# A change to a kernel

A Trainium2 kernel in raw Bass. Each change is traced through the code before it is run; then its result is given, and at the end why.

## The inputs

From the reference program:

~~~python
kernel_name = 'mk_seq_postln_d1_jaxref_r4_e3fa3f'
~~~

The reference program's inputs, by name, type and shape:

~~~text
L0_attn_x: float32 [4, 1024, 256]
L0_attn_w_wave: float32 [256, 24]
L0_attn_b_wave: float32 [24]
L0_attn_w_query: float32 [256, 128]
L0_attn_b_query: float32 [128]
L0_attn_key_weight: float32 [16]
L0_attn_w_se1: float32 [256, 64]
L0_attn_b_se1: float32 [64]
L0_attn_w_se2: float32 [64, 256]
L0_attn_b_se2: float32 [256]
L0_attn_w_out: float32 [256, 256]
L0_ffn_ln1_w: float32 [256]
L0_ffn_ln1_b: float32 [256]
L0_ffn_w_qkv: float32 [256, 768]
L0_ffn_w_proj: float32 [256, 256]
L0_ffn_ln2_w: float32 [256]
L0_ffn_ln2_b: float32 [256]
L0_ffn_gate_w: float32 [256, 8]
L0_ffn_gate_b: float32 [8]
L0_ffn_w1: float32 [8, 256, 1024]
L0_ffn_w2: float32 [8, 1024, 256]
~~~

## The kernel

This version passes the check below. Parts that the changes do not touch are left out, as marked.

~~~python
import concourse.bass as bass
from concourse import mybir
from contextlib import ExitStack
F32 = mybir.dt.float32
BF16 = mybir.dt.bfloat16
I32 = mybir.dt.int32
U16 = mybir.dt.uint16
ALU = mybir.AluOpType
ACT = mybir.ActivationFunctionType
AX = mybir.AxisListType
P = 128
B, L, C = 4, 1024, 256
TOKENS = B * L
TILES = TOKENS // P
BT = L // P
KC = C // P
WH, POS, REACH = 8, 16, 16
WINDOWS = 17 * P + 4 * 2 * 16
WD = C // WH
STEPS = 2 * REACH + 1
NW = 3 * WH + WH * POS
SE = C // 4
H, DK = 16, 16
E, HID = 8, 1024
MT = TILES + E - 1
REGION = TOKENS + P
ROW = 2 * C + 4
EPS = 1e-5
class Chain:
    def __init__(self, eng, sem, base=0):
        self.eng, self.sem, self.base, self.n = eng, sem, base, 0
# ... lines 32 to 35 left out
    def wait(self, n=None):
# ... lines 37 to 40 left out
def build(nc, io, dr):
    with ExitStack() as top:
        sems = {}
        def sem(name):
            assert name not in sems
            sems[name] = top.enter_context(nc.semaphore(name))
            return sems[name]
        def sb(ctx, name, shape, dt=F32):
            return ctx.enter_context(nc.sbuf_tensor(name, shape, dt))
        def ps(ctx, name, shape, dt=F32):
            return ctx.enter_context(nc.psum_tensor(name, shape, dt))
        ident = sb(top, "ident", [P, P])
        identb = sb(top, "identb", [P, P], BF16)
# ... lines 54 to 59 stand in the diff
            par["alpha"] = sb(wave, "par_alpha", [P, TILES, WH])
            par["beta"] = sb(wave, "par_beta", [P, TILES, WH])
            weights = sb(wave, "ws_A", [P, WH // 2, WINDOWS])
# ... lines 63 to 69 stand in the diff
        w_in = sem("experts_in")
        first_in = sb(top, "first_y", [P, 4, C]), sb(top, "first_y0", [P, 4, C])
        first_loaded = sem("pg_y_in"), [sem(f"pg_y0_in{i}") for i in range(2)]
        yn, y_out = [sb(top, f"at_yn{i}", [P, 8, 2, 2 * DK]) for i in range(2)], [sem(f"at_y_out{i}") for i in range(2)]
# ... lines 74 to 80 stand in the diff
        expert, at = sb(top, "expert", [1, MT], I32), sb(top, "tile_row", [1, MT], I32)
        row, row_in = [sb(top, f"ex_row{i}", [P, ROW]) for i in range(8)], [sem(f"ex_row_in{i}") for i in range(8)]
# ... lines 83 to 89 stand in the diff
    zeroed, made = sem("ident_zeroed"), sem("ident_made")
    with nc.Block() as block:
        @block.gpsimd
        def _(pool):
            nc.gpsimd.memset(ident[:], 0.0).then_inc(zeroed, 1)
# ... lines 95 to 101 left out
class Grid:
    NK = REACH + 1
    FAR = 100
    def __init__(self, sb, weights):
        words = weights[:].rearrange("p h n -> p (h n)")
        self.steps = sb("grid_steps", [P, STEPS])
        self.ks = sb("grid_ks", [P, self.NK], BF16)
        self.far = sb("grid_far", [P, self.NK], BF16)
        self.spread = words[:, 0:1024].rearrange("p (n k) -> p n k", k=REACH)
        self.tanhs = words[:, 1024:1792].rearrange("p (t n h) -> p t n h", n=3, h=WH)
        self.qk = words[:, 1792:2048].rearrange("p (t h) -> p t h", h=WH)
def project_waves(nc, sem, sb, ps, io, ident, lpos, grid):
    xb = [sb(f"pw_x{i}", [P, BT, C]) for i in range(2)]
# ... lines 115 to 117 left out
    bias = sb("pw_bias", [P, NW])
# ... lines 119 to 123 left out
    w_in, x_in = sem("wave_w_in"), [sem(f"wave_x_in{i}") for i in range(2)]
    turned, evac, mm = sem("wave_x_turned"), sem("wave_xT_ready"), sem("wave_projected")
    made = sem("grid_made")
    biased, silued, tanhed, qprod, qkd = (sem("wave_" + n) for n in ("biased", "silued", "tanhed", "qk_products", "qk_summed"))
# ... lines 128 to 130 left out
    def row(a, n):
        return a.rearrange("(o n) -> o n", o=1).to_broadcast([P, n])
    with nc.Block() as block:
# ... lines 134 to 159 left out
        def _(a):
# ... lines 161 to 171 left out
            for b in range(B):
# ... lines 173 to 180 left out
                at = tanhs[:, b * BT:(b + 1) * BT, :, :]
# ... lines 182 to 185 left out
        def _(pe):
# ... lines 187 to 196 left out
            for b in range(B):
# ... lines 198 to 207 left out
                last.then_inc(mm, 1)
        @block.vector
        def _(dve):
            def evacuate(b):
                dve.wait_ge(turned, b + 1)
                if b >= 2:
                    dve.wait_ge(mm, b - 1)
                nc.vector.tensor_copy(xT[b % 2][:, 0, :], pT[:, 0, :]).then_inc(evac, 1)
            evacuate(0)
            dve.wait_ge(w_in, 5 * 16)
            for b in range(B):
                if b + 1 < B:
                    evacuate(b + 1)
                dve.wait_ge(mm, b + 1)
                if b:
                    dve.wait_ge(silued, b)
                nc.vector.tensor_tensor(pre[:].rearrange("p (s t) n -> p s t n", t=2), pW3,
                                        bias[:].unsqueeze(1).unsqueeze(1).to_broadcast([P, BT // 2, 2, NW]),
                                        ALU.add).then_inc(biased, 1)
                dve.wait_ge(silued, b + 1)
                nc.vector.tensor_tensor(prod[:].rearrange("p t (h d) -> p (t h) d", h=WH),
                                        act[:, :, 3 * WH:NW].rearrange("p t (h d) -> p t h d", h=WH),
                                        kw[:].unsqueeze(1).to_broadcast([P, BT * WH, POS]).rearrange("p (t h) d -> p t h d", h=WH),
                                        ALU.mult).then_inc(qprod, 1)
                dve.wait_ge(qprod, b + 1)
# ... lines 233 to 239 stand in the diff
    G = 4
    QUAD = WH // 2
# ... lines 242 to 247 left out
    WTOT = sum(width[0])
    assert WTOT == sum(width[1]) == WINDOWS
    slots = [[(j, r) for j in range(BT) for r in range(G) if j in near(g, r)] for g in range(2)]
    NS = len(slots[0])
# ... lines 252 to 254 left out
    NCH = 3
    UCH = NCH * (1 + WH)
    WMAX = max(map(max, width))
    RING = 3
    KSTEPS, KSTEP0 = 3, 6
    FULL0, FREE0, READY0, MM0, OUT0, ROUNDED0 = 2 * UCH, RING, WH * G, 2, 2, 2
    XLOADS = 16 * (1 + 2 * WH)
    assert UCH % RING == 0
    def chunk(h, c):
        n = NS + (G if h is None or h % QUAD == QUAD - 1 else 0)
        return range(n * c // NCH, n * (c + 1) // NCH)
    def home(h, s):
# ... lines 267 to 292 stand in the diff
        GL = LANES // GROUPS
        hold = [t[:].rearrange("p s l -> p (s l)") for t in AT]
# ... lines 295 to 306 left out
        slope, top = (am[:, :, w, :].rearrange("p g (h t) -> p g h t", t=TILES) for w in range(2))
# ... lines 308 to 326 left out
        with nc.Block() as block, nc.allow_non_contiguous_dma(reason="per-channel vectors"):
            @block.sync
            def _(sp):
                def load_x(b):
                    if b >= 2:
                        sp.wait_ge(mm, MM0 + (b - 1) * 4)
                    sp.dma_start(xb[b % 2][:], x[b]).then_inc(x_in[b % 2], 16)
                    for h in range(WH):
                        p = h % QUAD * 2 * EDGE
                        of_head = x[b, :, :, h * WD:(h + 1) * WD]
                        sp.dma_start(xe[b % 2][p:p + EDGE, NEAR + 1:BT, h, :], of_head[P - EDGE:P, 0:BT - NEAR - 1, :]).then_inc(x_in[b % 2], 16)
                        sp.dma_start(xe[b % 2][p + EDGE:p + 2 * EDGE, 0:BT - NEAR - 1, h, :], of_head[0:EDGE, NEAR + 1:BT, :]).then_inc(x_in[b % 2], 16)
# ... lines 339 to 344 stand in the diff
                for dst, src in later:
                    sp.dma_start(dst, src).then_inc(later_in, 16)
                store(0, 0)
                for i in range(B - 1):
                    store(i * 2, 1)
                    store(i * 2 + 1, 0)
                    store(i * 2 + 1, 1)
                    if i + 2 < B:
# ... lines 353 to 362 stand in the diff
                nc.gpsimd.iota(rows[:, EDGE:EDGE + L], pattern=[[1, L]], base=0, channel_multiplier=0,
                               allow_small_or_imprecise_dtypes=True).then_inc(rows_made, 1)
                nc.gpsimd.memset(rows[:, 0:EDGE], OUTSIDE).then_inc(rows_made, 1)
                nc.gpsimd.memset(rows[:, EDGE + L:2 * EDGE + L], OUTSIDE).then_inc(rows_made, 1)
                for e in xe:
# ... lines 368 to 371 left out
                def unit(n, g):
                    pool.wait_ge(full, FULL0 + (n - 1) * UCH + NCH)
                    for r in range(G):
                        pool.wait_ge(kstep, KSTEP0 + (n * G + r + 1) * KSTEPS)
                        nc.gpsimd.tensor_tensor(HE[:, r, :, :, :], edges(HB[:], [0, QUAD], g, r), none, ALU.add).then_inc(hit_edge, 1)
                    for q in range(2):
                        pool.wait_ge(full, FULL0 + (n - 1) * UCH + NCH * (1 + QUAD * (q + 1)))
                        for r in range(G):
                            pool.wait_ge(ready, READY0 + (n * WH + QUAD * q + QUAD - 1) * G + r + 1)
                            nc.gpsimd.tensor_tensor(AE[q][:, r, :, :, :], edges(A[:], [WTOT, QUAD], g, r), none, ALU.add).then_inc(edge, 1)
# ... lines 382 to 387 left out
            def _(a):
                a.sem_inc(ready, READY0)
                a.sem_inc(acc_out, OUT0)
                def locate(n, g, r):
                    t = slice(n * G + r, n * G + r + 1)
                    a.wait_ge(rounded, n * G + r + 1)
                    nc.scalar.activation(raw[r % 2][:, 0:width[g][r]], mrows(g, r), ACT.Identity,
                                         bias=par["mid"][:, t], scale=par["invf"][:, t]).then_inc(raw_ready, 1)
                def place(n, g, r):
                    w, t = width[g][r], slice(n * G + r, n * G + r + 1)
                    a.wait_ge(rounded, ROUNDED0 + n * G + r + 1)
                    nc.scalar.activation(pos[r % 2][:, 0:w], step[r % 2][:, 0:w], ACT.Identity,
                                         bias=par["lpos"][:, t], scale=par["freq"][:, t]).then_inc(placed, 1)
                def exps(n, g, h):
# ... lines 402 to 404 left out
                    for r in range(G):
# ... lines 406 to 408 left out
                        nc.scalar.activation(A[:, h % QUAD, cols(g, r)], KB[g][:, cols(g, r)], ACT.Exp,
                                             bias=par["beta"][:, t, h], scale=par["alpha"][:, t, h]).then_inc(ready, 1)
# ... lines 411 to 436 left out
                nc.scalar.activation(P_[:, :, 0].rearrange("p (g n) -> p g n", g=GROUPS), am[:, :, 1, :], ACT.Exp, scale=-1.0).then_inc(powers, 1)
                a.wait_ge(ranges, SPACED)
                nc.scalar.activation(env, reach, ACT.Exp, scale=-1.0).then_inc(powers, 1)
# ... lines 440 to 456 left out
                for i in range(B - 1):
                    unit(i * 2 + 1, 1, False, False)
# ... lines 459 to 464 stand in the diff
                v = nc.vector
                dve.sem_inc(free, FREE0)
# ... lines 467 to 469 left out
                def steps(n, g, r, link):
                    w, k = width[g][r], n * G + r
                    t, u = slice(n * G + r, n * G + r + 1), r % 2
                    if link == 0:
                        dve.wait_ge(raw_ready, k + 1)
                        v.tensor_scalar(step[u][:, 0:w], raw[u][:, 0:w], MAGIC, MAGIC, ALU.add, ALU.subtract).then_inc(whole, 1)
# ... lines 476 to 482 left out
                    elif link == LATER:
                        dve.wait_ge(placed, k + 1)
                        v.scalar_tensor_tensor(out=pos[u][:, 0:w], in0=pos[u][:, 0:w], scalar=par["phase"][:, t],
                                               in1=mrows(g, r), op0=ALU.add, op1=ALU.subtract).then_inc(kstep, 1)
                    elif link == LATER + 1:
                        dve.wait_ge(kstep, KSTEP0 + k * KSTEPS + 1)
                        dve.wait_ge(full, FULL0 + (n - 1) * UCH + NCH)
# ... lines 490 to 571 left out
                v.tensor_tensor(top, top, m2, ALU.max).then_inc(ranges, 1)
                v.tensor_tensor(reach, over(gain, NK), along(grid.ks), ALU.mult).then_inc(ranges, 1)
# ... lines 574 to 583 left out
                v.tensor_tensor(lanes(par["alpha"][:]), slope, heads(gain), ALU.subtract)
                dve.wait_ge(powers, LOGGED)
                v.scalar_tensor_tensor(out=lanes(par["beta"][:]), in0=top, scalar=-1.0, in1=lnD,
                                       op0=ALU.mult, op1=ALU.subtract).then_inc(ranges, 1)
                unit(0, 0, True, False)
                for i in range(B - 1):
# ... lines 590 to 595 stand in the diff
                pe.sem_inc(mm, MM0)
                def turn(n, g, h, c):
                    if c == 0 and h is None:
                        pe.wait_ge(kstep, KSTEP0 + (n + 1) * G * KSTEPS)
                    elif c == 0:
                        pe.wait_ge(ready, READY0 + (n * WH + h + 1) * G)
                    q = (c if h is None else NCH * (1 + h) + c)
                    pe.wait_ge(free, n * UCH + q + 1)
# ... lines 604 to 609 left out
                    for s in m:
                        to = slice((s - m[0]) * P, (s - m[0] + 1) * P)
                        if s < NS:
                            j, r = slots[g][s]
                            at = off[g][r] + EDGE + (j - near(g, r)[0]) * P
# ... lines 615 to 623 left out
                def products(n, g, hq, i):
                    at = n // 2 % 2
                    order = [j for j in range(BT) if any(jj == j for jj, _ in slots[g])]
                    if i == 0:
                        pe.wait_ge(free, FREE0 + n * UCH + NCH * (1 + QUAD * (hq + 1)))
                        pe.wait_ge(acc_out, OUT0 + (n - 1) * 2 + hq + 1)
                        for r in range(G):
                            for h4 in range(QUAD):
                                nc.tensor.matmul(acc[hq][h4 * WD:(h4 + 1) * WD, r * P:(r + 1) * P],
                                                 xe[at][:, G * g + r, QUAD * hq + h4, :],
                                                 AT[hq][:, home(QUAD - 1, NS + r), :], start=(r == 0), stop=False)
                        return
                    j = order[i - 1]
                    rs = [r for jj, r in slots[g] if jj == j]
                    s = slots[g].index((j, rs[0]))
                    for h4 in range(QUAD):
                        h = QUAD * hq + h4
                        last = nc.tensor.matmul(acc[hq][h4 * WD:(h4 + 1) * WD, rs[0] * P:(rs[-1] + 1) * P],
                                                xb[at][:, j, h * WD:(h + 1) * WD],
                                                AT[hq][:, home(h, s):home(h, s) + len(rs), :],
                                                start=False, stop=(i == len(order)))
                    if i == len(order):
                        last.then_inc(mm, 1)
                NJ = 1 + G + NEAR
                AT0, AT1 = (18, 19, 21, 22, 24, 25, 26), (5, 7, 8, 10, 11, 13, 14)
                assert NCH * 5 + RING <= AT0[0] and RING <= AT1[0] and len(AT0) == len(AT1) == NJ
                def unit(n, g, first, last):
                    for q in range(UCH):
# ... lines 652 to 654 left out
                        if q in AT0:
                            if q == AT0[0] and g == 0:
                                pe.wait_ge(x_in[n // 2 % 2], XLOADS * (n // 4 + 1))
# ... lines 658 to 672 left out
                for j in range(GROUPS):
                    pe.wait_ge(ranges, weighed(j))
                    for k in range(NK):
                        last = nc.tensor.matmul(acc[1][:, j * GL:(j + 1) * GL], ident[:], X[:, k, j * GL:(j + 1) * GL],
# ... lines 677 to 679 left out
                unit(0, 0, True, False)
                for i in range(B - 1):
# ... lines 682 to 689 stand in the diff
    FULL = ROWS + 3
    RING = 4
# ... lines 692 to 698 left out
def attention_buffers(sem, sb):
# ... lines 700 to 709 left out
    a.one_rows, a.red, a.mxmm, a.topped, a.topT, a.split, a.rows_in = (sem("at_" + n) for n in (
        "ones", "reduced", "maxima", "top", "topT", "top_split", "top_rows"))
    return a
def gate_weights(sb, io):
    wse1, wse2, wout = sb("gp_wse1", [P, KC, SE]), sb("gp_wse2", [2 * SE, KC, P]), sb("gp_wout", [P, KC, C])
    wqkv, bse1, bse2 = sb("gp_wqkv", [P, KC, 3 * C]), sb("gp_bse1", [2 * SE, 1]), sb("gp_bse2", [P, KC])
    ln_w, ln_b = sb("gp_lnw", [P, KC]), sb("gp_lnb", [P, KC])
    loads = [(wse1[:], io["L0_attn_w_se1"].rearrange("(k p) n -> p k n", p=P)),
             (wse2[0:SE], io["L0_attn_w_se2"].rearrange("s (k p) -> s k p", p=P)),
             (wse2[SE:], io["L0_attn_w_se2"].rearrange("s (k p) -> s k p", p=P)),
             (wout[:], io["L0_attn_w_out"].rearrange("(k p) n -> p k n", p=P)),
             (wqkv[:], io["L0_ffn_w_qkv"].rearrange("(k p) n -> p k n", p=P)),
             (bse1[0:SE], io["L0_attn_b_se1"].rearrange("(s o) -> s o", o=1)),
             (bse1[SE:], io["L0_attn_b_se1"].rearrange("(s o) -> s o", o=1)),
             (bse2[:], io["L0_attn_b_se2"].rearrange("(k p) -> p k", p=P)),
# ... lines 725 to 741 stand in the diff
    seen, warm = sb("gp_seen", [P, 1]), sb("gp_warm", [P, 1])
    ve, rs, vn, rs2 = (sb("gp_" + n, [P, T]) for n in ("ve", "rs", "vn", "rs2"))
    zT = sb("gp_zT", [P, KC, N])
    rest = [sb(f"gp_rest{i}", [P, N]) for i in range(4)]
    split = [sb(f"gp_split{i}", [P, 3, N], BF16) for i in range(4)]
    vb = sb("gp_v", [P, T, H, 2 * DK])
    pA, pO, pM = ps("gp_pA", [P, KC, N]), ps("gp_pO", [P, T, C]), ps("gp_pM", [P, N])
    p1, pE = pA[:, 0, 0:HALF], pO[:].rearrange("p (h k) c -> p h k c", k=KC)
    negT = pM[0:att.PIECES, 0:P]
    LATE = [pM[:], pO[:, 0:2, :].rearrange("p t c -> p (t c)"), pO[:, 2:4, :].rearrange("p t c -> p (t c)")]
# ... lines 752 to 759 stand in the diff
    y_out, v_out, s_out = att.y0_out, att.v_out, att.split_out
    INV = 6
    oT_d = dr["outT"].rearrange("(k p) n -> p k n", p=P)
    x_d = io["L0_attn_x"].rearrange("b l c -> (b l) c")
    WAITS = 16 * (len(weights) + 2)
    def tokens(d, i):
        return d[bass.ds(i * N, N), :].rearrange("(t p) c -> p t c", p=P)
    def ahead(eng, chunk):
        chunk(0, None, True)
        chunk(1, 0, True)
        for i in range(2, CHUNKS - 1):
            chunk(i, i - 1, True)
        chunk(CHUNKS - 1, CHUNKS - 2, False)
    with nc.Block() as block, nc.allow_non_contiguous_dma(reason="per-channel vectors"):
# ... lines 774 to 785 stand in the diff
                sp.dma_start(dst.rearrange("s (k p) n -> k p s n", p=P)[q % 2, :, :, bass.ds(c * N, N)],
                             split[q][:]).then_inc(s_out[q], 16)
            def store_v(c):
                sp.wait_ge(vd, c * 2 + 2)
                sp.dma_start(tokens(dr["v"], c), vb[:].rearrange("p t h d -> p t (h d)")).then_inc(v_out, 16)
            def load_scores(u):
# ... lines 792 to 797 left out
                for n, (pq, pk) in enumerate(att.STACK):
                    rows = slice(n * DK, (n + 1) * DK)
                    sp.dma_start(att.qst[u][rows, :, :], part(dr["qs"], pq)).then_inc(att.ld[u], 16)
                    sp.dma_start(att.kst[u][rows, :, :], part(dr["ks"], pk)).then_inc(att.ld[u], 16)
                sp.dma_start(att.vst[u][:].rearrange("p t h d -> p t (h d)"),
                             dr["v"][0:L, u * (4 * DK):(u + 1) * (4 * DK)].rearrange("(t p) n -> p t n", p=P)).then_inc(att.v_in[u], 16)
            def chunk(i, prev):
# ... lines 805 to 811 left out
                if i + 2 < CHUNKS:
                    load_sums(i + 2)
                sp.wait_ge(y0d, i * T + T)
                sp.dma_start(tokens(dr["y0"], i), y0[:]).then_inc(y_out, 16)
# ... lines 816 to 825 stand in the diff
                chunk(i, i - 1)
            sp.wait_ge(att.split, att.TOPS)
            for n in range(3):
                sp.dma_start(att.qst[0][att.ROWS + n:att.ROWS + n + 1, :, :].rearrange("o h (t n) -> o (h t) n", t=BT),
                             att.top3[0][:, n, :]).then_inc(att.rows_in, 16)
            for q in range(4):
                store_split(CHUNKS - 1, q)
# ... lines 833 to 844 stand in the diff
                for k in range(KC):
                    a.wait_ge(se2, i * EXCITES + EXCITES)
                    nc.scalar.activation(th[:, k, :].rearrange("p (h n) -> p h n", h=2), pE[:, :, k, :], ACT.Tanh, bias=hb2[:, k:k + 1], scale=0.5).then_inc(tanhed, 1)
            def output(i):
                a.wait_ge(outed, i + 1)
                a.wait_ge(added, i)
                nc.scalar.activation(so[:], pO[:], ACT.Silu, scale=0.5).then_inc(silu3, 1)
            def z(i):
                a.wait_ge(turned, i + 1)
                for k in range(KC):
                    nc.scalar.activation(zT[:, k, :], pA[:, k, :], ACT.Identity, bias=ln_b[:, k:k + 1],
                                         scale=ln_w[:, k:k + 1]).then_inc(zd, 1)
            def top(c, q):
                a.wait_ge(part, c * PARTS + q + 1)
                a.wait_ge(s_out[q], c * 16)
                a.activation(split[q][:, 0, :], pQ[q % 3][:], ACT.Copy, scale=DK ** -0.5 if q < 2 else 1.0).then_inc(hi, 1)
                a.wait_ge(left, c * 4 + q + 1)
                a.activation(split[q][:, 1, :], rest[q][:], ACT.Copy).then_inc(midd, 1)
            def values(c, q):
                a.wait_ge(part, c * PARTS + q + 1)
                a.wait_ge(v_out, c * 16)
                a.copy(vb[:, 2 * (q - 4):2 * (q - 4) + 2, :, 0:DK],
                       pQ[q % 3][:].rearrange("p (t h d) -> p t h d", t=2, h=H)).then_inc(vd, 1)
            def chunk(i, prev, more):
                output(i)
                if prev is not None:
                    top(prev, 0)
                if more:
                    gate_in(i + 1)
                if prev is not None:
                    top(prev, 1)
                    top(prev, 2)
                if more:
                    gate_out(i + 1)
                if prev is not None:
                    top(prev, 3)
# ... lines 881 to 888 stand in the diff
            for q in range(4, 6):
                values(CHUNKS - 1, q)
            nc.scalar.activation(warm[:], hb2[:, 0:1], ACT.Exp)
# ... lines 892 to 899 stand in the diff
                    dve.wait_ge(lo, (c - 1) * 4 + q + 1)
                v.scalar_tensor_tensor(out=rest[q][:], in0=pQ[q % 3][:], scalar=DK ** -0.5 if q < 2 else 1.0,
# ... lines 902 to 904 left out
                v.tensor_tensor(split[q][:, 2, :], rest[q][:], split[q][:, 1, :], ALU.subtract).then_inc(lo, 1)
            def gate_sums(i):
# ... lines 907 to 913 stand in the diff
                w, m = n // att.MAXIMA, n % att.MAXIMA
                dve.wait_ge(att.mxmm, n + 1)
# ... lines 916 to 929 left out
                v.tensor_tensor(t[:, 2, :], att.tail[:], t[:, 1, :], ALU.subtract).then_inc(att.split, 1)
            def chunk(i, prev, more):
# ... lines 932 to 938 stand in the diff
                dve.wait_ge(stats, i * T + T)
                v.tensor_copy(seen[:], st[:, T - 1, 0:1]).then_inc(waited, 1)
                for t in range(T):
# ... lines 942 to 949 left out
                if i:
                    dve.wait_ge(y_out, i * 16)
# ... lines 952 to 956 left out
                for t in range(T):
                    dve.wait_ge(y0d, i * T + t + 1)
# ... lines 959 to 964 left out
                if more:
                    gate_sums(i + 1)
                peaks(i, 6, 7)
                if prev is not None:
                    remain(prev, 3)
# ... lines 970 to 976 stand in the diff
            split_tops()
            peak(att.MAXIMA)
            peak(att.MAXIMA + 1)
            for q in range(4):
                remain(CHUNKS - 1, q)
# ... lines 982 to 984 left out
            low(CHUNKS - 1, 3)
# ... lines 986 to 988 left out
        def _(pool):
            g = nc.gpsimd
            g.memset(eps[:], EPS).then_inc(ones, 1)
            g.memset(power[:], -0.5).then_inc(ones, 1)
            g.memset(vb[:, :, :, DK:2 * DK], 1.0).then_inc(ones, 1)
            pool.wait_ge(ones, 3)
            for k in att.kst:
                g.memset(k[att.ROWS:att.FULL, :, :], 1.0).then_inc(att.one_rows, 1)
            pool.wait_ge(att.one_rows, att.RING)
            def chunk(i):
                c = Chain(pool, inv, i * INV)
                pool.wait_ge(aggred, i * T + T)
                pool.wait_ge(n1d, i * T)
# ... lines 1002 to 1010 left out
        def _(pe):
            pe.wait_ge(w_in, WAITS)
            def parts(c, q):
# ... lines 1014 to 1023 left out
                else:
                    for t in range(2):
                        for k in range(KC):
                            tile = 2 * (q - 4) + t
                            last = nc.tensor.matmul(pQ[q % 3][:, t * C:(t + 1) * C], zT[:, k, tile * P:(tile + 1) * P],
                                                    wqkv[:, k, 2 * C:3 * C], start=(k == 0), stop=(k == KC - 1))
                last.then_inc(part, 1)
            def squeeze(i):
                pe.wait_ge(o_in, i * 16 + 16)
                if i:
                    pe.wait_ge(silu1, i)
                if i >= 2:
                    pe.wait_ge(zd, (i - 1) * KC)
                for k in range(KC):
                    for h in range(2):
                        last = nc.tensor.matmul(pA[h * SE:(h + 1) * SE, 0, 0:HALF], wse1[:, k, :],
                                                oT[:, bass.ds(i % 2, 1), k, h * HALF:(h + 1) * HALF], start=(k == 0), stop=(k == KC - 1))
                last.then_inc(se1, 1)
            def excite(i):
                pe.wait_ge(silu1, i + 1)
                if i:
                    pe.wait_ge(silu3, i)
                for k in range(KC):
                    for h in range(2):
                        nc.tensor.matmul(pE[:, h, k, :], wse2[h * SE:(h + 1) * SE, k, :],
                                         s1[h * SE:(h + 1) * SE, :], start=True, stop=True).then_inc(se2, 1)
            def peak(n):
# ... lines 1051 to 1054 left out
                if w:
                    pe.wait_ge(silu3, CHUNKS)
# ... lines 1057 to 1067 left out
            def chunk(i, prev, more):
# ... lines 1069 to 1077 left out
                last.then_inc(outed, 1)
# ... lines 1079 to 1095 left out
                pe.wait_ge(silu1, i + 2 if more else i + 1)
                for t in range(T):
                    pe.wait_ge(n1d, i * T + t + 1)
# ... lines 1099 to 1106 stand in the diff
            nc.tensor.transpose(negT, att.top_[:], ident[:]).then_inc(att.topT, 1)
# ... lines 1108 to 1110 left out
            for q in range(PARTS):
                parts(CHUNKS - 1, q)
# ... lines 1113 to 1115 left out
def attention(nc, sem, sb, ps, io, dr, ident, w2, w_in, later, later_in, first_in, first_loaded, yn, y_out, att):
    UNITS = B * H // 2
    STACK, ROWS, FULL, RING, LOADS = att.STACK, att.ROWS, att.FULL, att.RING, att.LOADS
    PIECES, MAXIMA, TOPS, TURN, PER = att.PIECES, att.MAXIMA, att.TOPS, att.TURN, att.PER
    HALF = L // 2
    CHUNKS = TOKENS // HALF
# ... lines 1122 to 1126 left out
    topped, topT, split, rows_in = att.topped, att.topT, att.split, att.rows_in
# ... lines 1128 to 1134 left out
    oed, oT, yd, rd = (sem("at_" + n) for n in ("acc_out", "outT", "y", "rden"))
    negT = pm[0:PIECES, 0:2, :, :].rearrange("p t h d -> p (t h d)")
    with nc.Block() as block, nc.allow_non_contiguous_dma(reason="per-channel vectors"):
# ... lines 1138 to 1287 left out
        def _(pe):
# ... lines 1289 to 1311 left out
            def values(w, u, s):
# ... lines 1313 to 1315 left out
                for p in range(2):
                    for h in range(2):
                        at = (2 * p + h) * 2 * DK
# ... lines 1319 to 1355 left out
def projection_weights(sb, io):
    wp, gw, gb = sb("pg_wproj", [P, KC, C]), sb("pg_gw", [P, KC, E]), sb("pg_gb", [P, E])
    ln_w, ln_b = sb("pg_lnw", [P, KC]), sb("pg_lnb", [P, KC])
    loads = [(wp[:], io["L0_ffn_w_proj"].rearrange("(k p) n -> p k n", p=P)),
             (gw[:], io["L0_ffn_gate_w"].rearrange("(k p) n -> p k n", p=P)),
             (gb[:], io["L0_ffn_gate_b"].rearrange("(o n) -> o n", o=1).to_broadcast([P, E])),
# ... lines 1362 to 1368 stand in the diff
    T = max(SIZES)
    N = T * P
    INV = 2
    wp, gw, gb, ln_w, ln_b = weights
    yc = first_in[0]
    y0 = [first_in[1], sb("pg_y0", [P, T, C])]
    yT, zT = sb("pg_yT", [P, KC, N]), sb("pg_zT", [P, KC, N])
    RING = 4
# ... lines 1377 to 1379 left out
    hot, lower, ones = sb("pg_hot", [P, T, E], BF16), sb("pg_lower", [P, P], BF16), sb("pg_ones", [P, P], BF16)
    back, next_, region = sb("pg_back", [P, E]), sb("pg_next", [P, E]), sb("pg_region", [P, E])
    place, mine, slotf = sb("pg_place", [P, T, E]), sb("pg_mine", [P, T, E]), sb("pg_slotf", [P, T])
    slot = sb("pg_slot", [P, TILES], I32)
    padrow, pad = sb("pg_padrow", [P, ROW]), sb("pg_pad", [1, E], I32)
    tiles, start, hop = sb("pg_tiles", [1, E]), sb("pg_start", [1, E]), sb("pg_hop", [1, E])
# ... lines 1386 to 1392 stand in the diff
    pC = ps("pg_pC", [P, T + 1, E])
    summed, numbered, hotd, counted, placed, padded, route, table = (sem("pg_" + n) for n in (
# ... lines 1395 to 1398 left out
    consts = sem("pg_consts")
    y_in, y0_in = first_loaded
    turned, yTd, outed, added, stats, waited, aggred, rooted, inv, n2d, nT, zd, gated = (sem("pg_" + n) for n in (
        "turned", "yT", "projected", "added", "stats", "waited", "aggr", "root", "rstd", "n2", "n2T", "zT", "gate"))
    ROUTE, PLACES, CONSTS, TABLE = 5, 4, 13, 14
    WAITS = 16 * len(weights)
    def tokens(d, i):
        return d[FIRST[i] * P:FIRST[i + 1] * P, :].rearrange("(t p) c -> p t c", p=P)
# ... lines 1407 to 1411 left out
    with nc.Block() as block, nc.allow_non_contiguous_dma(reason="per-channel vectors"):
        @block.sync
        def _(sp):
# ... lines 1415 to 1425 left out
            for e in range(0, E, 2):
                row = sp.value_load(pad[0:1, e:e + 1], min_val=0, max_val=E * REGION - P)
# ... lines 1428 to 1431 left out
            row = sp.value_load(at[0:1, 0:1], min_val=0, max_val=E * REGION - P)
# ... lines 1433 to 1484 left out
        def _(a):
# ... lines 1486 to 1491 left out
            def scale(i):
# ... lines 1493 to 1495 left out
                for k in range(KC):
                    a.activation(zT[:, k, 0:SIZES[i] * P], pN[:, k, 0:SIZES[i] * P], ACT.Identity, bias=ln_b[:, k:k + 1],
                                 scale=ln_w[:, k:k + 1]).then_inc(zd, 1)
# ... lines 1499 to 1504 left out
            def normalise(i):
# ... lines 1506 to 1509 left out
                for t in range(SIZES[i]):
                    a.activation(rows[i % RING][:, t, 0:C], x2[i % 2][:, t, :], ACT.Identity, bias=shift[:, t:t + 1],
                                 scale=rs[:, t:t + 1]).then_inc(n2d, 1)
# ... lines 1513 to 1696 left out
    turned, zd, up, gelu, down, added = (sem("ex_" + n) for n in ("turned", "zT", "up", "gelu", "down", "added"))
    first_turned, consts, stats, waited, aggred, inv, outd = (sem("ex_" + n) for n in ("first_turned", "consts", "stats", "waited", "aggr", "rstd", "out"))
# ... lines 1699 to 1825 left out
SCRATCH = {
# ... lines 1827 to 1838 left out
def kernel(**inputs):
# ... lines 1840 to 1843 left out
    arrays, io = {}, {}
    for name in _INS:
        a = _np.ascontiguousarray(inputs[name])
        arrays[f"in_{name}"] = a
        io[name] = nc.dram_tensor(f"in_{name}", list(a.shape), mybir.dt.from_np(a.dtype), kind="ExternalInput").ap()
    io["out"] = nc.dram_tensor("out_0", [B, L, C], F32, kind="ExternalOutput").ap()
    dr = {n: nc.dram_tensor(f"scratch_{n}", shape, dt, kind="Internal").ap() for n, (shape, dt) in SCRATCH.items()}
# ... lines 1851 to 1853 left out
~~~

## The check

Each version is built for the chip and then run in the instruction-level simulator with its race detector on. The run must end, and the outputs must be finite and agree with the reference within bounds. A version can fail by a data race, a semaphore race, a deadlock, NaN or inf, wrong values, a read of memory that it has not written, or a refusal by the build. The simulator fills memory that was never written with NaN and refuses most reads of bytes that still belong to an earlier tile.

## Change 1, to the kernel above

~~~diff
--- before.py
+++ after.py
@@ -54,6 +54,7 @@
         constants(nc, sem, ident, identb)
         gates, gate_loads = gate_weights(lambda *a: sb(top, *a), io)
         gates_in = sem("gate_weights_in")
+        opening = Opening(sem, lambda *a: sb(top, *a))
         with ExitStack() as wave:
             par = {n: sb(wave, "par_" + n, [P, TILES]) for n in ("freq", "phase", "invf", "mid", "kmin", "kmax")}
             par["lpos"] = sb(wave, "par_lpos", [P, TILES])
@@ -63,7 +64,7 @@
             grid = Grid(lambda *a: sb(wave, *a), weights)
             with ExitStack() as ctx:
                 project_waves(nc, sem, lambda *a: sb(ctx, *a), lambda *a: ps(ctx, *a), io, ident, par["lpos"], grid)
-            wave_sampling(nc, sem, sb, ps, io, dr, ident, identb, par, weights, grid, gate_loads, gates_in)
+            wave_sampling(nc, sem, sb, ps, io, dr, ident, identb, par, weights, grid, gates, gate_loads, gates_in, opening)
         projs, proj_loads = projection_weights(lambda *a: sb(top, *a), io)
         projs_in = sem("projection_weights_in")
         w2 = sb(top, "w2", [P, HID // P, E, C])
@@ -74,7 +75,7 @@
         with ExitStack() as both:
             att = attention_buffers(sem, lambda *a: sb(both, *a))
             with ExitStack() as ctx:
-                gate_and_project(nc, sem, lambda *a: sb(ctx, *a), lambda *a: ps(ctx, *a), io, dr, ident, gates, gates_in, att)
+                gate_and_project(nc, sem, lambda *a: sb(ctx, *a), lambda *a: ps(ctx, *a), io, dr, ident, gates, gates_in, opening, att)
             with ExitStack() as ctx:
                 attention(nc, sem, lambda *a: sb(ctx, *a), lambda *a: ps(ctx, *a), io, dr, ident, w2, w_in, proj_loads, projs_in,
                           first_in, first_loaded, yn, y_out, att)
@@ -83,7 +84,7 @@
         w1, w1_in = [sb(top, f"ex_w1{i}", [P, KC, HID]) for i in range(3)], [sem(f"ex_w1_in{i}") for i in range(3)]
         with ExitStack() as ctx:
             project_and_route(nc, sem, lambda *a: sb(ctx, *a), lambda *a: ps(ctx, *a), io, dr, ident, projs, projs_in, expert, at, first_in, first_loaded,
-                              [(s, 32 * (B * H // 2 // 4)) for s in y_out], row, row_in, w1, w1_in)
+                              [(s, 32 * (B * H // 2 // 4)) for s in y_out], row, row_in, w1, w1_in, opening.residuals)
         with ExitStack() as ctx:
             experts(nc, sem, lambda *a: sb(ctx, *a), lambda *a: ps(ctx, *a), io, dr, ident, w2, projs, expert, at, row, row_in, w1, w1_in)
 def constants(nc, sem, ident, identb):
@@ -233,7 +234,7 @@
                 nc.vector.reduce_sum(qk[:, b * BT:(b + 1) * BT, :], prod[:].rearrange("p t (h d) -> p t h d", h=WH),
                                      AX.X).then_inc(qkd, 1)
             dve.wait_ge(qkd, B)
-def wave_sampling(nc, sem, sb, ps, io, dr, ident, identb, par, A, grid, later, later_in):
+def wave_sampling(nc, sem, sb, ps, io, dr, ident, identb, par, A, grid, gates, later, later_in, opening):
     MAGIC = 1.5 * 2.0 ** 23
     NEAR, EDGE = 2, 16
     OUTSIDE = -1.0e6
@@ -267,26 +268,27 @@
         return h % QUAD * NS + s
     with ExitStack() as ctx:
         AT = [sb(ctx, f"ws_AT{q}", [P, HEADS, P]) for q in range(2)]
-        KB = [sb(ctx, f"ws_steps{g}", [P, WTOT], BF16) for g in range(2)]
+        KB = [opening.steps, sb(ctx, "ws_steps", [P, WTOT], BF16)]
         HB = sb(ctx, "ws_hit", [P, WTOT], BF16)
-        HT = [sb(ctx, f"ws_hitT{g}", [P, NS + G, P], BF16) for g in range(2)]
+        HT = [opening.hits, sb(ctx, "ws_hitT", [P, NS + G, P], BF16)]
         AE = [sb(ctx, f"ws_AE{q}", [P, G, QUAD, 2, EDGE]) for q in range(2)]
         HE = sb(ctx, "ws_hitE", [P, G, QUAD, 2, EDGE], BF16)
         raw, pos = ([sb(ctx, f"ws_{n}{i}", [P, WMAX]) for i in range(2)] for n in ("raw", "pos"))
         step, size = ([sb(ctx, f"ws_{n}{i}", [P, WMAX], BF16) for i in range(2)] for n in ("step", "size"))
-        xb = [sb(ctx, f"ws_x{i}", [P, BT, C]) for i in range(2)]
-        xe = [sb(ctx, f"ws_xe{i}", [P, BT, WH, WD]) for i in range(2)]
+        xb = [opening.x, sb(ctx, "ws_x", [P, BT, C])]
+        xe = [opening.xe, sb(ctx, "ws_xe", [P, BT, WH, WD])]
         zero = sb(ctx, "ws_zero", [P, 1])
         rows = sb(ctx, "ws_rows", [P, L + 2 * EDGE])
         ot = [sb(ctx, f"ws_ot{i}", [P, G * P]) for i in range(2)]
         pA = [ps(ctx, f"ws_pA{i}", [P, 8 * P]) for i in range(RING)]
         acc = [ps(ctx, f"ws_acc{i}", [P, G * P]) for i in range(2)]
+        squeezed, excited = pA[0][:, 0:opening.HALF], pA[1][:].rearrange("p (h k n) -> p h k n", h=2, k=KC)
         rows_made, xe_zero = sem("ws_rows_made"), sem("ws_xe_zero")
         x_in = [sem(f"ws_x_in{i}") for i in range(2)]
         hit_edge, edge = sem("ws_hit_edge"), sem("ws_exp_edge")
         raw_ready, whole, rounded, placed, sized, kstep = (sem("ws_" + n) for n in ("raw", "whole", "rounded", "placed", "sized", "kgen"))
         ready, full, free, mm, acc_out = (sem("ws_" + n) for n in ("exp", "chunk_full", "chunk_free", "products", "acc_out"))
-        ot_out = [sem(f"ws_ot_out{i}") for i in range(2)]
+        ot_out = opening.out_stored
         x = io["L0_attn_x"].rearrange("b (t p) c -> b p t c", p=P)
         outT = dr["outT"].rearrange("(q p) n -> q p n", p=P)
         NK, LANES, GROUPS = Grid.NK, WH * TILES, 4
@@ -339,6 +341,14 @@
                 def store(n, hq):
                     sp.wait_ge(acc_out, OUT0 + n * 2 + hq + 1)
                     sp.dma_start(outT[hq, :, n * (G * P):(n + 1) * (G * P)], ot[hq][:]).then_inc(ot_out[hq], 16)
+                def open_gate():
+                    sp.wait_ge(mm, MM0 + (2 * B - 2) * 2)
+                    for hq in range(2):
+                        sp.wait_ge(ot_out[hq], 16 * 2)
+                    for i in range(2):
+                        sp.dma_start(opening.oT[:, i, :, :], dr["outT"].rearrange("(k p) n -> p k n", p=P)[:, :, i * (G * P):(i + 1) * (G * P)]).then_inc(opening.o_in, 16)
+                    sp.wait_ge(ready, READY0 + (2 * B - 1) * (WH * G))
+                    sp.dma_start(opening.xc, io["L0_attn_x"].rearrange("b l c -> (b l) c")[0:G * P, :].rearrange("(t p) c -> p t c", p=P)).then_inc(opening.x_in, 16)
                 sp.wait_ge(xe_zero, 3)
                 load_x(0)
                 load_x(1)
@@ -353,10 +363,9 @@
                         load_x(i + 2)
                     store(i * 2 + 2, 0)
                 store(2 * B - 2, 1)
+                open_gate()
                 store(2 * B - 1, 0)
                 store(2 * B - 1, 1)
-                for hq in range(2):
-                    sp.wait_ge(ot_out[hq], 16 * 2 * B)
                 sp.wait_ge(later_in, 16 * len(later))
             @block.gpsimd
             def _(pool):
@@ -459,6 +468,14 @@
                     unit(i * 2 + 2, 0, False, False)
                 unit(2 * B - 1, 1, False, True)
                 drain(2 * B - 1, 0)
+                a.wait_ge(later_in, 16 * len(later))
+                a.wait_ge(opening.se1, 1)
+                nc.scalar.activation(opening.s1, squeezed, ACT.Silu, bias=gates[4][:, 0:1]).then_inc(opening.silu1, 1)
+                a.wait_ge(opening.half, 1)
+                a.wait_ge(opening.se2, opening.EXCITES)
+                for k in range(KC):
+                    nc.scalar.activation(opening.th[:, k, :].rearrange("p (h n) -> p h n", h=2), excited[:, :, k, :], ACT.Tanh,
+                                         bias=opening.hb2[:, k:k + 1], scale=0.5).then_inc(opening.tanhed, 1)
                 drain(2 * B - 1, 1)
             @block.vector
             def _(dve):
@@ -590,6 +607,12 @@
                     unit(i * 2 + 1, 1, False, False)
                     unit(i * 2 + 2, 0, False, False)
                 unit(2 * B - 1, 1, False, True)
+                dve.wait_ge(later_in, 16 * len(later))
+                v.tensor_scalar(opening.hb2[:], gates[5][:], 0.5, None, ALU.mult).then_inc(opening.half, 1)
+                dve.wait_ge(opening.tanhed, KC)
+                dve.wait_ge(opening.o_in, 16)
+                v.scalar_tensor_tensor(out=opening.gated, in0=opening.th, scalar=1.0, in1=opening.oT[:, 0, :, :],
+                                       op0=ALU.add, op1=ALU.mult).then_inc(opening.gate, 1)
             @block.tensor
             def _(pe):
                 pe.sem_inc(full, FULL0)
@@ -682,8 +705,41 @@
                     unit(i * 2 + 1, 1, False, False)
                     unit(i * 2 + 2, 0, False, False)
                 unit(2 * B - 1, 1, False, True)
-                for i in range(NJ):
+                pe.wait_ge(later_in, 16 * len(later))
+                pe.wait_ge(opening.o_in, 16)
+                pe.wait_ge(free, 2 * B * UCH + 1)
+                for k in range(KC):
+                    for h in range(2):
+                        last = nc.tensor.matmul(squeezed[h * SE:(h + 1) * SE, :], gates[0][:, k, :],
+                                                opening.oT[:, 0, k, h * opening.HALF:(h + 1) * opening.HALF], start=(k == 0), stop=(k == KC - 1))
+                last.then_inc(opening.se1, 1)
+                for i in range(2):
                     products(2 * B - 1, 1, 1, i)
+                pe.wait_ge(opening.silu1, 1)
+                pe.wait_ge(free, 2 * B * UCH + 2)
+                for k in range(KC):
+                    for h in range(2):
+                        nc.tensor.matmul(excited[:, h, k, :], gates[1][h * SE:(h + 1) * SE, k, :], opening.s1[h * SE:(h + 1) * SE, :],
+                                         start=True, stop=True).then_inc(opening.se2, 1)
+                for i in range(2, NJ):
+                    products(2 * B - 1, 1, 1, i)
+class Opening:
+    T = 4
+    N = T * P
+    HALF = N // 2
+    EXCITES = 2 * KC
+    def __init__(self, sem, sb):
+        x, xe, steps, hits = sb("lent_x", [P, 2048]), sb("lent_xe", [P, 2048]), sb("lent_steps", [P, WINDOWS // 2]), sb("lent_hits", [P, 21 * P // 2])
+        self.x, self.xe = x[:].rearrange("p (t c) -> p t c", t=BT), xe[:].rearrange("p (t h d) -> p t h d", t=BT, h=WH)
+        self.steps, self.hits = steps[:].bitcast(BF16), hits[:].bitcast(BF16).rearrange("p (s l) -> p s l", l=P)
+        self.oT = x[:].rearrange("p (o k n) -> p o k n", o=2, k=KC)
+        self.th, self.gated = (xe[:, i * KC * self.N:(i + 1) * KC * self.N].rearrange("p (k n) -> p k n", k=KC) for i in range(2))
+        self.xc, self.s1 = steps[:, 0:self.T * C].rearrange("p (t c) -> p t c", c=C), hits[:, 0:self.HALF]
+        self.residuals = [x[:, i * self.T * C:(i + 1) * self.T * C].rearrange("p (t c) -> p t c", c=C) for i in range(2)]
+        self.hb2 = sb("gp_hb2", [P, KC])
+        self.o_in, self.x_in, self.half = (sem("gp_" + n) for n in ("o_in", "x_in", "half_bias"))
+        self.se1, self.silu1, self.se2, self.tanhed, self.gate = (sem("gp_" + n) for n in ("se1", "silu1", "se2", "tanh", "gated"))
+        self.out_stored = [sem(f"ws_ot_out{i}") for i in range(2)]
 class Scores:
     STACK = [(0, 0), (0, 1), (1, 0), (1, 1), (0, 2), (2, 0)]
     ROWS = DK * len(STACK)
@@ -725,17 +781,12 @@
              (ln_w[:], io["L0_ffn_ln1_w"].rearrange("(k p) -> p k", p=P)),
              (ln_b[:], io["L0_ffn_ln1_b"].rearrange("(k p) -> p k", p=P))]
     return (wse1, wse2, wout, wqkv, bse1, bse2, ln_w, ln_b), loads
-def gate_and_project(nc, sem, sb, ps, io, dr, ident, weights, w_in, att):
-    T = 4
-    N = T * P
-    HALF = N // 2
-    EXCITES = 2 * KC
+def gate_and_project(nc, sem, sb, ps, io, dr, ident, weights, w_in, opening, att):
+    T, N, HALF, EXCITES = opening.T, opening.N, opening.HALF, opening.EXCITES
     CHUNKS = TOKENS // N
     PARTS = 6
     wse1, wse2, wout, wqkv, bse1, bse2, ln_w, ln_b = weights
-    hb2 = sb("gp_hb2", [P, KC])
-    oT, xc = sb("gp_oT", [P, 2, KC, N]), sb("gp_x", [P, T, C])
-    s1, th, gated = sb("gp_s1", [P, HALF]), sb("gp_th", [P, KC, N]), sb("gp_gated", [P, KC, N])
+    hb2, oT, xc, s1, th, gated = opening.hb2, opening.oT, opening.xc, opening.s1, opening.th, opening.gated
     so, res, y0, n1 = sb("gp_so", [P, T, C]), sb("gp_res", [P, T, C]), sb("gp_y0", [P, T, C]), sb("gp_n1", [P, T, C])
     st, mv = sb("gp_st", [P, T, 6]), sb("gp_mv", [P, T, 2])
     eps, power = sb("gp_eps", [P, T]), sb("gp_power", [P, T])
@@ -752,8 +803,9 @@
     AHEAD = 2
     FIRST = CHUNKS - att.MAXIMA // 8
     pQ = [ps(f"gp_pQ{i}", [P, N]) for i in range(3)]
-    o_in, x_in, ones, half = (sem("gp_" + n) for n in ("o_in", "x_in", "consts", "half_bias"))
-    se1, silu1, se2, tanhed, gate, outed, silu3 = (sem("gp_" + n) for n in ("se1", "silu1", "se2", "tanh", "gated", "wout", "silu3"))
+    o_in, x_in = opening.o_in, opening.x_in
+    se1, silu1, se2, tanhed, gate = opening.se1, opening.silu1, opening.se2, opening.tanhed, opening.gate
+    ones, outed, silu3 = (sem("gp_" + n) for n in ("consts", "wout", "silu3"))
     added, stats, aggred, inv, y0d, n1d, turned, zd = (sem("gp_" + n) for n in ("added", "stats", "aggr", "rstd", "y0", "n1", "turned", "z"))
     part, hi, left, midd, lo, vd = (sem("gp_" + n) for n in ("part", "hi", "rest", "mid", "lo", "v"))
     waited = sem("gp_waited")
@@ -774,12 +826,13 @@
         @block.sync
         def _(sp):
             def load_sums(i):
-                if i >= 2:
-                    sp.wait_ge(se1, i)
+                sp.wait_ge(se1, i)
+                for stored in opening.out_stored:
+                    sp.wait_ge(stored, 16 * (i + 1))
                 sp.dma_start(oT[:, bass.ds(i % 2, 1), :, :].rearrange("p o k n -> p (o k) n"), oT_d[:, :, bass.ds(i * N, N)]).then_inc(o_in, 16)
             def load_x(i):
                 sp.wait_ge(added, i)
-                sp.dma_start(xc[:], tokens(x_d, i)).then_inc(x_in, 16)
+                sp.dma_start(xc, tokens(x_d, i)).then_inc(x_in, 16)
             def store_split(c, q):
                 sp.wait_ge(lo, c * 4 + q + 1)
                 dst = dr["qs"] if q < 2 else dr["ks"]
@@ -816,10 +869,6 @@
                 if prev is not None:
                     store_split(prev, 3)
                     store_v(prev)
-            load_sums(0)
-            load_x(0)
-            sp.wait_ge(se1, 1)
-            load_sums(1)
             chunk(0, None)
             chunk(1, 0)
             for i in range(2, CHUNKS):
@@ -833,12 +882,11 @@
             store_v(CHUNKS - 1)
         @block.scalar
         def _(a):
-            a.wait_ge(half, 1)
             def gate_in(i):
                 a.wait_ge(se1, i + 1)
                 if i:
                     a.wait_ge(se2, i * EXCITES)
-                nc.scalar.activation(s1[:], p1, ACT.Silu, bias=bse1[:, 0:1]).then_inc(silu1, 1)
+                nc.scalar.activation(s1, p1, ACT.Silu, bias=bse1[:, 0:1]).then_inc(silu1, 1)
             def gate_out(i):
                 if i:
                     a.wait_ge(gate, i)
@@ -881,8 +929,6 @@
                     values(prev, 4)
                     values(prev, 5)
                 z(i)
-            gate_in(0)
-            gate_out(0)
             ahead(a, chunk)
             for q in range(4):
                 top(CHUNKS - 1, q)
@@ -892,8 +938,6 @@
         @block.vector
         def _(dve):
             v = nc.vector
-            dve.wait_ge(w_in, WAITS)
-            v.tensor_scalar(hb2[:], bse2[:], 0.5, None, ALU.mult).then_inc(half, 1)
             def remain(c, q):
                 dve.wait_ge(hi, c * 4 + q + 1)
                 if c:
@@ -907,7 +951,7 @@
                 dve.wait_ge(tanhed, i * KC + KC)
                 if i:
                     dve.wait_ge(outed, i)
-                v.scalar_tensor_tensor(out=gated[:], in0=th[:], scalar=1.0,
+                v.scalar_tensor_tensor(out=gated, in0=th, scalar=1.0,
                                        in1=oT[:, bass.ds(i % 2, 1), :, :].rearrange("p o k n -> p (o k) n"), op0=ALU.add,
                                        op1=ALU.mult).then_inc(gate, 1)
             def peak(n):
@@ -932,7 +976,7 @@
                 peaks(i, 0, 2)
                 dve.wait_ge(silu3, i + 1)
                 dve.wait_ge(x_in, i * 16 + 16)
-                v.tensor_tensor(res[:], so[:], xc[:], ALU.add).then_inc(added, 1)
+                v.tensor_tensor(res[:], so[:], xc, ALU.add).then_inc(added, 1)
                 dve.wait_ge(added, i + 1)
                 for t in range(T):
                     v.bn_stats(st[:, t, :], res[:, t, :]).then_inc(stats, 1)
@@ -970,7 +1014,6 @@
                     low(prev, 2)
                     low(prev, 3)
                 peaks(i, 7, 8)
-            gate_sums(0)
             ahead(dve, chunk)
             dve.wait_ge(att.red, att.MAXIMA)
             v.tensor_tensor(att.top_[:], att.mx[0][:, :, 0], att.mx[0][:, :, 1], ALU.max).then_inc(att.topped, 1)
@@ -1099,8 +1142,6 @@
                     for k in range(KC):
                         last = nc.tensor.transpose(pA[:, k, t * P:(t + 1) * P], n1[:, t, k * P:(k + 1) * P], ident[:])
                 last.then_inc(turned, 1)
-            squeeze(0)
-            excite(0)
             ahead(pe, chunk)
             pe.wait_ge(att.topped, 1)
             pe.wait_ge(att.red, att.MAXIMA)
@@ -1362,7 +1403,7 @@
              (ln_w[:], io["L0_ffn_ln2_w"].rearrange("(k p) -> p k", p=P)),
              (ln_b[:], io["L0_ffn_ln2_b"].rearrange("(k p) -> p k", p=P))]
     return (wp, gw, gb, ln_w, ln_b), loads
-def project_and_route(nc, sem, sb, ps, io, dr, ident, weights, w_in, expert, at, first_in, first_loaded, y_out, first_rows, rows_in, w1, w1_in):
+def project_and_route(nc, sem, sb, ps, io, dr, ident, weights, w_in, expert, at, first_in, first_loaded, y_out, first_rows, rows_in, w1, w1_in, x2):
     SIZES = [4] * (TILES // 4 - 1) + [2, 2]
     FIRST = [sum(SIZES[:i]) for i in range(len(SIZES) + 1)]
     CHUNKS = len(SIZES)
@@ -1386,7 +1427,6 @@
     below, earlier = sb("pg_below", [1, E, E]), sb("pg_earlier", [1, E, E])
     js, begun, hops = sb("pg_js", [1, MT]), sb("pg_begun", [1, MT, E]), sb("pg_hops", [1, MT, E])
     exf, atf, js128 = (sb("pg_" + n, [1, MT]) for n in ("exf", "atf", "js128"))
-    x2 = [sb(f"pg_x2{i}", [P, T, C]) for i in range(2)]
     st, mv, seen = sb("pg_st", [P, T, 6]), sb("pg_mv", [P, T, 2]), sb("pg_seen", [P, 1])
     eps, root, rs, shift = sb("pg_eps", [P, 1]), *(sb("pg_" + n, [P, T]) for n in ("root", "rs", "shift"))
     pY, pO, pN, pG = ps("pg_pY", [P, KC, N]), ps("pg_pO", [P, T, C]), ps("pg_pN", [P, KC, N]), ps("pg_pG", [P, T, E])
~~~

### Trace

1. Hunks in order.
   - `build` creates `Opening` before the wave stage and passes it on.
   - `wave_sampling` takes `xb[0]`, `xe[0]`, `KB[0]`, `HT[0]` and `ot_out` from it, and names `squeezed` on `pA[0]` and `excited` on `pA[1]`.
   - SP gains `open_gate` (two loads on `o_in`, one on `x_in`) and drops the final `ot_out` wait.
   - ACT gains Silu and Tanh, DVE gains `hb2` and `gated`, PE gains squeeze and excite.
   - `class Opening` carves `oT`, `th`, `gated`, `xc`, `s1` and `residuals` out of lent buffers.
   - `gate_and_project` drops its first squeeze, excite, gate and loads, and `load_sums` waits on `out_stored`.
   - `project_and_route` takes `x2` from the lent `x`.

2. Shapes. `x` has 2048 words: BT*C = 8*256, and 2*KC*N = 2*2*512. `th` and `gated` take 1024 words each of `xe`. `steps` has 1152 words, which is 2304 bf16 = `WINDOWS`; `xc` needs 4*256 = 1024. `hits` has 21*128/2 = 1344 words and `s1` needs 256. `residuals` are two pieces of 1024 words. All fit. That NS + G is 21 depends on the unseen `near`.

3. Is `xb[0]`/`xe[0]` still read when `open_gate` loads `oT`? `products` uses `at = n // 2 % 2`, so units 4 and 5 are the last on slot 0. The wait is `mm >= 2 + 6*2 = 14`, and `mm` reaches MM0 + 12 when both products of n = 5 have finished. Batch 3 goes to slot 1. Closed for `x`. `th` and `gated` on `xe` are written later still, downstream of `o_in`.

4. Is outT landed for the columns read? The two loads read columns 0:512 and 512:1024, stored by n = 0 and n = 1. SP waits `ot_out[hq] >= 32`. Stores up to n = 6 were issued on the same semaphores. Each is issued after `acc_out` for its n, from the single buffer `ot[hq]`; whether the drain waits for the previous store lies in left-out lines. If it does, 32 means stores 0 and 1.

5. `xc` lies over `KB[0]`. SP waits `ready >= READY0 + 7*32`, which is all exps through n = 6, the last g = 0 unit. The printed readers of `KB[g]` are those activations. Its DVE writes for n = 6 come before them. Closed as far as printed.

6. PSUM reuse. 8 units of 27 chunks give 216 chunks, and `free` starts at 3. `free >= 217` means 214 chunks evacuated, the last being chunk 213, with 213 % 3 = 0: `pA[0]`. `free >= 218` covers chunk 214, `pA[1]`. Each `pA` has 1024 fp32, two banks of its own, so the DVE evacuation of `pA[2]` is elsewhere. In the squeeze, the h = 0 and h = 1 groups are open together, but on partitions 0-63 and 64-127, different quadrants. In the excite each group is one matmul with start and stop. No bits are spoiled.

7. `s1` over `HT[0]`: the Silu follows `se1`, which follows `free >= 217`, far past unit 6's chunks (189 in all), so the evacuations reading HT[0] are past. Fine.

8. Can the new waits form a cycle? PE squeeze needs `o_in`, which needs SP past `store(6, 1)`, hence ACT's drain(6, 1), plus the n = 6 exps for `xc` only after the oT loads. ACT's Silu needs `se1`; PE's `products(7,1,1,0)` needs `free` at 219 and `acc_out` at 2 + 12 + 2 = 16, which drain(6, 1) gives. ACT's Tanh needs `half`, from DVE after `later_in`, and `se2`, from PE after `silu1`. `drain(2 * B - 1, 1)` comes after, needing PE's remaining products, which wait for nothing from it. No cycle.

9. The two loads of `open_gate`. The loop `for i in range(2)` issues oT[:, 0] and oT[:, 1] back to back, each `.then_inc(opening.o_in, 16)`, with nothing between. PE then does `pe.wait_ge(opening.o_in, 16)` and reads `opening.oT[:, 0, k, ...]`; DVE does `dve.wait_ge(opening.o_in, 16)` and reads the same half. Does 16 mean that load 0 has landed?

10. The removed code was `load_sums(0)`, `load_x(0)`, `sp.wait_ge(se1, 1)`, `load_sums(1)`. There `se1` came from a squeeze that had passed `o_in >= 16`, so only one load on `o_in` was in flight. The new loop has lost that wait. The Trainium skill, on DMA, says that each transfer's increments come from up to 16 engines finishing independently, and that with two transfers in flight on one semaphore the count can be filled by the later transfer's early engines before the first has fully landed. It wants one semaphore per slot in flight. Being on the one SP queue is no defence: the same page says completion is not FIFO per issuing engine. So the value 16 can be met by increments of load 1.

11. Does another wait cover it? PE's neighbours are `later_in` (loads issued earlier) and `free` (DVE only). Neither involves load 0. SP's `sp.wait_ge(ready, ...)` comes after both loads. DVE's `tanhed` descends from PE's same ambiguous wait. Nothing closes the question: it is a real fault, and two engines' waits carry it.

12. Later stage. `load_sums(i)` waits `se1 >= i` and `out_stored >= 16*(i+1)`; first call is i = 2. A wait `o_in >= 32` for squeeze(1) covers both opening loads, and load 2 waits for `se1` 2, so those are serial. `load_x(1)` waits `added` 1. The dropped `WAITS` on DVE is replaced by `later_in` in the wave. The dropped `half` wait of ACT is replaced in the wave too.

13. Space. The lent buffers hold 6592 words, about 26 KB a partition, through attention and experts, while x2 (8 KB) leaves project_and_route. The total cannot be formed from the printed lines.

14. Weighing. Steps 9 to 11 give a wait for 16 that either of two unordered loads can meet. The pattern is present on every schedule, since SP always issues both without a pause, though which increment arrives first can vary. Its data side is an unordered read of `oT[:, 0]`, but the check should first name the semaphore. The remaining risk is space. A semaphore race on `gp_o_in` is forecast.

Verdict before the run: it fails with a semaphore race (chance of passing: 14 in 100).

### Result

The version failed with a semaphore race.

~~~text
SemaphoreRace: PE (I-4634) waits for semaphore $103 gp_o_in >= 16, which can be met by SP (I-452) (incremented it to 16) and also by SP (I-453) (incremented it to 32): on hardware the wait may pass after either.
~~~

## Trying a fix

Steps 9 to 11 found it: I-452 (to 16) and I-453 (to 32) are `open_gate`'s loads, I-4634 PE's wait on `gp_o_in`. Load 1 must follow load 0's landing. The dropped `ot_out` wait likewise let the last stores outlive `ot`; it returns.

~~~diff
--- before.py
+++ after.py
@@ -347,4 +347,5 @@
                         sp.wait_ge(ot_out[hq], 16 * 2)
                     for i in range(2):
+                        sp.wait_ge(opening.o_in, 16 * i)
                         sp.dma_start(opening.oT[:, i, :, :], dr["outT"].rearrange("(k p) n -> p k n", p=P)[:, :, i * (G * P):(i + 1) * (G * P)]).then_inc(opening.o_in, 16)
                     sp.wait_ge(ready, READY0 + (2 * B - 1) * (WH * G))
@@ -367,4 +368,6 @@
                 store(2 * B - 1, 0)
                 store(2 * B - 1, 1)
+                for hq in range(2):
+                    sp.wait_ge(ot_out[hq], 16 * 2 * B)
                 sp.wait_ge(later_in, 16 * len(later))
             @block.gpsimd
~~~

Load 1's increments now follow SP's wait for load 0's 16, so PE's and DVE's waits for 16 have one meaning. That wait needs only an issued load, and the final wait of 128 needs only eight issued stores on each semaphore, so no cycle arises. Space is unchanged. The remaining risk is a data race or wrong value in the lent buffers whose other users stand in left-out lines. Chance of passing: 77 in 100.

The patched version passed the check.

The run confirms that the two hunks together pass; the patched version was not run on a chip. SP's wait between the loads cures the fault but holds load 1, and the `xc` load after it, until load 0 has landed. The restored `ot_out` wait takes back the change's removal of it, so SP again leaves the stage only after every store from `ot` has landed. No run tested it alone, and its need was guessed from unprinted addresses.

## Why change 1 failed

For a wait for at least a count, an increment that it did not count is safe when ordered after the wait or after the increments that it counted. That is the check's rule; why it matters is on the Trainium skill's DMA page. Before the change `sp.wait_ge(se1, 1)` ordered load 1 after PE's wait; in `open_gate` load 1 was ordered after neither. A chip could read a stale `oT[:, 0]`, though no such run is shown.

The trace in hindsight. The forecast was right. Steps 9 to 11 decided it, on the true cause, and step 10 names the lost `se1` wait. The numbers that bear on reuse hold: 216 chunks, `free` 217 and 218, `mm` 14, `acc_out` 16 and 6592 words. Step 1 records the dropped final `ot_out` wait, yet no step follows it, so step 14's "remaining risk is space" is incomplete. Whether the last stores from `ot` were safe against the next stage's writes stays open: the message says nothing of it, and the patched version restores the wait, so its pass does not tell. Step 4 rests on left-out drain lines, and step 11's "`free` (DVE only)" on partly left-out increments.

To carry over. When a change moves loads ahead of their consumer, check whether a removed wait was keeping a single transfer in flight per semaphore; where a wait counts only the first of two DMAs on one semaphore, the second must be issued after that wait or after the first's full count has arrived. Otherwise give each DMA its own semaphore, or let the consumer wait for the count of both.
